# A change to a kernel

A Trainium2 kernel in Tile. Each change is traced through the code before it is run; then its result is given, and at the end why.

## The inputs

From the reference program:

~~~python
kernel_name = 'mk_conv_attn_hybrid_d2_conv_nchw256_99c4c0'
~~~

The reference program's inputs, by name, type and shape:

~~~text
x: float32 [2, 256, 48, 48]
L0_conv_Wq: float32 [256, 256]
L0_conv_bq: float32 [256]
L0_conv_Wk: float32 [256, 256]
L0_conv_bk: float32 [256]
L0_conv_Wv: float32 [256, 256]
L0_conv_bv: float32 [256]
L0_conv_Wp: float32 [64, 2]
L0_conv_bp: float32 [64]
L0_conv_Wfc: float32 [2304, 256]
L0_conv_w1: float32 [256, 1, 3, 3]
L0_conv_w2: float32 [256, 1, 3, 3]
L0_conv_rate1: float32 []
L0_conv_rate2: float32 []
L1_attn_W_in: float32 [1160, 256]
L1_attn_conv_w: float32 [640, 4]
L1_attn_conv_b: float32 [640]
L1_attn_dt_bias: float32 [8]
L1_attn_A_log: float32 [8]
L1_attn_Dp: float32 [8]
L1_attn_gnorm_w: float32 [512]
L1_attn_norm_w: float32 [256]
L1_attn_W_out: float32 [256, 512]
L1_ffn_Wg: float32 [256, 8]
L1_ffn_bg: float32 [8]
L1_ffn_W1: float32 [8, 256, 1024]
L1_ffn_b1: float32 [8, 1024]
L1_ffn_W2: float32 [8, 1024, 256]
L1_ffn_b2: float32 [8, 256]
~~~

## The kernel

This version passes the check below. Parts that the changes do not touch are left out, as marked.

~~~python
from contextlib import ExitStack
import numpy as np
import concourse.bass as bass
import concourse.tile as tile
from concourse import mybir
from concourse._compat import with_exitstack
F32 = mybir.dt.float32
I32 = mybir.dt.int32
AF = mybir.ActivationFunctionType
ALU = mybir.AluOpType
AX = mybir.AxisListType
P = 128
B, C, H, W = 2, 256, 48, 48
N = H * W
NH = C // P
HD = 64
PAD = 3
QR, QC = 8, 16
NRB, NCB = H // QR, W // QC
NKEY = (QR + 2 * PAD) * (QC + 2 * PAD)
NEG = -3.0e38
DI, DS, SH = 512, 64, 8
NK = DI // P
CONV = DI + 2 * DS
NM = CONV // P
TB = QR * W
NJ = TB // P
NBLK = N // TB
E, HID = 8, 1024
NHC = HID // P
# ... lines 31 to 34 left out
RW = C + 4
BIG = 2 * P
KBIG, KSML = NT // BIG, NT // P
EARLY = -((-2 * N + E * (BIG - 1)) // BIG)
NBIG = -((-2 * NT + E * (BIG - 1)) // BIG)
# ... lines 40 to 49 stand in the diff
    for _use in _uses.split():
        BANKS[_use] = _uses.split()[0], _n
def _columns(*parts):
    d, n = {}, 0
    for name, k in parts:
# ... lines 55 to 57 left out
_VEC, NVEC = _columns(
    ("bq", NH), ("bk", NH), ("bv", NH), ("bp", 1), ("wp", 2), ("w1", NH * 9), ("w2", NH * 9), ("norm_w", NH),
    ("gnorm_w", NK), ("conv_w", NM * 4), ("conv_b", NM), ("Dp", NK),
)
_ROW, NROW = _columns(("dt_bias", SH), ("A_log", SH), ("bg", E), ("rate1", 1), ("rate2", 1))
_CST, NCST = _columns(
    ("ident", P), ("le", P), ("lt", P), ("group", P), ("lin", W), ("rank", E), ("tri", E * E), ("base", E),
    ("eid", E), ("kbig", E * KBIG), ("ksml", E * KSML), ("iota", NBIG), ("tok", NJ),
)
def bcast(ap, axis, shape):
# ... lines 68 to 100 stand in the diff
        self.ctx, self.tc, self.nc = ctx, tc, tc.nc
        self.ins, self.out = ins, out
    def pool(self, name, bufs, ctx=None, **kw):
        return (ctx or self.ctx).enter_context(self.tc.tile_pool(name=name, bufs=bufs, **kw))
    def bank(self, use):
        tag, n = BANKS[use]
        return self.ps.tile([P, 512], F32, tag=tag, name=tag, bufs=n)
    def setup(self):
        nc, ins = self.nc, self.ins
        self.ps = self.pool("ps", 1, space=bass.MemoryType.PSUM)
# ... lines 111 to 114 left out
        nc.sync.dma_start(cst, ins["cst"])
        vec = const.tile([P, NVEC], F32, name="vec")
        nc.sync.dma_start(vec, ins["vec"])
        row = const.tile([P, NROW], F32, name="row")
        nc.sync.dma_start(row, ins["row"].to_broadcast([P, NROW]))
        self.c = {k: cst[:, a:b] for k, (a, b) in _CST.items()}
        self.v = {k: vec[:, a:b] for k, (a, b) in _VEC.items()}
        self.r = {k: row[:, a:b] for k, (a, b) in _ROW.items()}
# ... lines 123 to 126 left out
        nc.vector.memset(self.ones, 1.0)
    def rsqrt(self, out, in_, eps, scale=1.0):
        nc = self.nc
        k = in_.shape[-1]
# ... lines 131 to 139 stand in the diff
            k = piece.shape[0]
            self.nc.tensor.transpose(ps[: piece.shape[-1], n : n + k], piece, self.ident[:k, :k])
            n += k
    def layer0_setup(self, ctx):
        nc, ins, v, r = self.nc, self.ins, self.v, self.r
        wts = self.pool("l0w", 1, ctx)
        w = {}
        for k in ("Wq", "Wk", "Wv"):
            w[k] = wts.tile([P, NH, C], F32, name=k)
            nc.sync.dma_start(w[k], ins[k].rearrange("(h p) o -> p h o", p=P))
        new = lambda name, shape: wts.tile(shape, F32, name=name)
        bq8, bkp, rbv = (new(k, [P, NH]) for k in ("bq8", "bkp", "rbv"))
# ... lines 152 to 154 left out
        w2r = new("w2r", [P, NH * 9])
        nc.vector.tensor_scalar(w2r, v["w2"], r["rate2"], None, ALU.mult)
        pec, per = new("pec", [P, W]), new("per", [P, H])
        nc.vector.tensor_scalar(pec, self.c["lin"], v["wp"][:, 0:1], None, ALU.mult)
        nc.vector.tensor_scalar(per, self.c["lin"], v["wp"][:, 1:2], None, ALU.mult)
        if PE_TAPS:
            diag = new("diag", [P, NH, PE_TAPS, P])
            for h in range(NH):
                for i, k in enumerate(TAPS[:PE_TAPS]):
                    nc.gpsimd.tensor_scalar(diag[:, h, i, :], self.ident, v["w1"][:, 9 * h + k : 9 * h + k + 1], None, ALU.mult)
            w["diag"] = diag
        self.l0 = dict(w, bq8=bq8, bkp=bkp, rbv=rbv, w2r=w2r, pec=pec, per=per)
# ... lines 167 to 172 stand in the diff
        for h in range(NH):
            x = xn[:, h, :]
            nc.sync.dma_start(x, self.ins["x"][b, h * P : (h + 1) * P, :])
            st = self.small.tile([P, 6, 6], F32, tag="gst", name="gst", bufs=2)
            for i in range(6):
                nc.vector.bn_stats(st[:, i, :], x[:, i * 384 : (i + 1) * 384])
            mv = self.small.tile([P, 2], F32, tag="gmv", name="gmv")
            nc.vector.bn_aggr(mv, st)
            ps = self.bank("keys")
            nc.tensor.matmul(ps[:, 0:1], lhsT=self.c["group"], rhs=mv[:, 0:1], start=True, stop=True)
            mean = self.small.tile([P, 1], F32, tag="gmean", name="gmean")
            nc.vector.tensor_copy(mean, ps[:, 0:1])
            d = self.small.tile([P, 1], F32, tag="gd", name="gd")
            nc.vector.tensor_sub(d, mv[:, 0:1], mean)
            vd = self.small.tile([P, 1], F32, tag="gvd", name="gvd")
            nc.vector.scalar_tensor_tensor(vd, d, d, mv[:, 1:2], ALU.mult, ALU.add)
            ps = self.bank("keys")
            nc.tensor.matmul(ps[:, 0:1], lhsT=self.c["group"], rhs=vd, start=True, stop=True)
            rstd = self.small.tile([P, 1], F32, tag="grstd", name="grstd")
            self.rsqrt(rstd, ps[:, 0:1], 1e-5)
            nc.vector.tensor_scalar(x, x, mean, rstd, ALU.subtract, ALU.mult)
            yield
        self.xn = xn
# ... lines 196 to 210 stand in the diff
        cols = slice(rb * TB, (rb + 1) * TB)
        val = self.att.tile([P, NJ, C], F32, tag="v", name="v", bufs=1)
        for j in range(NJ):
            ps = self.bank("keys")
            tok = slice(rb * TB + j * P, rb * TB + (j + 1) * P)
            self.project(ps[:, :C], lambda k: xn[:, k, tok], lambda k: l0["Wv"][:, k, :])
            nc.scalar.copy(val[:, j, :], ps[:, :C])
        nc.sync.dma_start(self.values[b][cols, :].rearrange("(j p) c -> p j c", p=P), val)
# ... lines 219 to 236 stand in the diff
        cols = slice(rb * TB, (rb + 1) * TB)
        for h in range(NH):
            ps = self.bank("keys")
            self.project(ps[:, :TB], lambda k: l0["Wq"][:, k, h * P : (h + 1) * P], lambda k: xn[:, k, cols])
            nc.scalar.activation(
                q[:, h].rearrange("p b (r c) -> p r b c", r=QR), ps[:, :TB].rearrange("p (r b c) -> p r b c", r=QR, b=NCB),
# ... lines 243 to 251 stand in the diff
            if PE_TAPS:
# ... lines 253 to 262 stand in the diff
                src, dst = grid(xn[:, h, :], H)[:, ri, ci], own[:, ro, co]
                w = self.v["w1"][:, 9 * h + k : 9 * h + k + 1]
                if i == 0 and PE_TAPS:
# ... lines 266 to 270 left out
                if i % 2 == 0:
                    yield
            nc.scalar.activation(own, own, AF.Relu)
# ... lines 274 to 279 stand in the diff
                x = grid(row["res"][:, h, :], QR)[:, ro, co]
                self.nc.vector.scalar_tensor_tensor(
                    x, row["hid"][:, h, ri.start - rb * QR + 1 : ri.stop - rb * QR + 1, ci], self.l0["w2r"][:, 9 * h + k : 9 * h + k + 1], x,
# ... lines 283 to 307 stand in the diff
                ps = self.bank("att")
                nc.tensor.matmul(
                    ps[:, :nkey], lhsT=row["q"][rows, h, cb, :],
                    rhs=key[rows, h, r0 - rb * QR + PAD : r1 - rb * QR + PAD, c0:c1], start=True, stop=True,
                )
                nc.vector.tensor_tensor_reduce(
                    prob[:, j, :nkey], ps[:, :nkey], mask[:, :nkey], 1.0, NEG, ALU.add, ALU.max, top[:, j : j + 1]
# ... lines 315 to 317 left out
            for j in range(2):
                nc.scalar.activation(
                    prob[:, j, :nkey], prob[:, j, :nkey], AF.Exp, bias=ntop[:, j : j + 1], accum_out=den[:, j : j + 1]
# ... lines 321 to 323 left out
            for j in range(2):
                nc.scalar.activation(prob[:, j, :nkey], prob[:, j, :nkey], AF.Copy, scale=rden[:, j : j + 1])
            yield
            pt = att.tile([P, 2, 3, P], F32, tag="pt", name="pt")
            for j in range(2):
                ps = self.bank("att")
                for i, (k0, nk) in enumerate(chunks):
                    nc.tensor.transpose(ps[:nk, i * P : (i + 1) * P], prob[:, j, k0 : k0 + nk], self.ident)
                nc.scalar.copy(pt[:step, j, : nch - 1, :].rearrange("p i q -> p (i q)"), ps[:step, : (nch - 1) * P])
                nc.scalar.copy(pt[:last, j, nch - 1, :], ps[:last, (nch - 1) * P : nch * P])
            yield
            po = self.bank("av")
            for i, (k0, nk) in enumerate(chunks):
                for j in range(2):
                    a = 2 * h + j
                    nc.tensor.matmul(
                        po[j * HD : (j + 1) * HD, :P], lhsT=val[:nk, i, a * HD : (a + 1) * HD], rhs=pt[:nk, j, i, :],
                        start=i == 0, stop=i == nch - 1,
                    )
            x = grid(row["res"][:, h, :], QR)[:, :, cb * QC : (cb + 1) * QC]
# ... lines 344 to 360 stand in the diff
                if 0 <= rb - 1 < NRB:
                    streams.append(self.layer0_queries(rb - 1, rows[b]))
                if rb == NRB and b + 1 < B:
                    streams[-1] = chain(streams[-1], self.group_norm(b + 1))
                if 0 <= rb < NRB:
# ... lines 366 to 373 stand in the diff
        new = lambda name, shape: wts.tile(shape, F32, name=name)
        win = new("win", [P, NH, DI + CONV])
        nc.sync.dma_start(win, ins["W_in"][:, : DI + CONV].rearrange("(h p) o -> p h o", p=P))
        wdg = new("wdg", [P, NH, SH + E])
        nc.sync.dma_start(wdg[:, :, :SH], ins["W_in"][:, DI + CONV :].rearrange("(h p) o -> p h o", p=P))
        nc.sync.dma_start(wdg[:, :, SH:], ins["Wg"].rearrange("(h p) o -> p h o", p=P))
        wout = new("wout", [P, NK, C + E])
        nc.sync.dma_start(wout[:, :, :C], ins["W_out"].rearrange("(h p) o -> p h o", p=P))
# ... lines 382 to 384 left out
        dph = new("dph", [P, NK])
        nc.vector.tensor_scalar(dph, v["Dp"], 0.5, None, ALU.mult)
        with ExitStack() as tmp:
            wo = self.pool("wo", 1, tmp).tile([P, NH, DI], F32, name="wo")
            nc.sync.dma_start(wo, ins["W_outT"].rearrange("(h p) o -> p h o", p=P))
            ps = self.bank("front")
            for k in range(NK):
                self.project(
                    ps[:, k * E : (k + 1) * E], lambda h: wo[:, h, k * P : (k + 1) * P], lambda h: wdg[:, h, SH:]
                )
            self.project(ps[:, NK * E : (NK + 1) * E], lambda h: self.ones, lambda h: wdg[:, h, SH:])
            nc.vector.tensor_copy(wout[:, :, C:], ps[:, : NK * E].rearrange("p (k e) -> p k e", k=NK))
            sg = new("sg", [P, E])
            nc.vector.tensor_copy(sg, ps[:, NK * E : (NK + 1) * E])
        for k in range(NH):
            for w in (win[:, k, :], wdg[:, k, :SH]):
                nc.gpsimd.tensor_scalar(w, w, v["norm_w"][:, k : k + 1], None, ALU.mult)
        for k in range(NK):
            w = wout[:, k, :]
            nc.gpsimd.tensor_scalar(w, w, v["gnorm_w"][:, k : k + 1], None, ALU.mult)
        states = [new(f"state{i}", [P, NK, P]) for i in range(2)]
        for s in states:
            nc.gpsimd.memset(s, 0.0)
# ... lines 408 to 418 stand in the diff
        mv = small.tile([P, NJ, 2], F32, tag="lmv", name="lmv")
        for j in range(NJ):
            ps = self.bank("front")
            self.transposes(ps, [x[:, h, j * P : (j + 1) * P] for h in range(NH)])
            nc.scalar.copy(t[:, j, :], ps[:, :C])
# ... lines 424 to 437 left out
        tr = m.tile([P, NJ, C], F32, tag="tr", name="tr", bufs=3)
# ... lines 439 to 445 left out
        xnt = m.tile([P, NH, 3 + TB], F32, tag="xnt", name="xnt", bufs=3)
        if blk == 0:
            nc.gpsimd.memset(xnt[:, :, 0:3], 0.0)
        else:
            nc.gpsimd.tensor_copy(xnt[:, :, 0:3], self.xnt[b][:, :, TB:])
        self.xnt[b] = xnt
        for k in range(NH):
            ps = self.bank("front")
            self.transposes(ps, [t[:, j, k * P : (k + 1) * P] for j in range(NJ)])
            nc.scalar.copy(xnt[:, k, 3:], ps[:, :TB])
        yield
        pd = self.bank("front")
        for j in range(NJ):
            cols = slice(3 + j * P, 3 + (j + 1) * P)
            self.project(pd[:, j * 16 : (j + 1) * 16], lambda k: xnt[:, k, cols], lambda k: wdg[:, k, :])
# ... lines 461 to 464 left out
        ga = small.tile([P, NJ, E], F32, tag="ga", name="ga", bufs=3)
# ... lines 466 to 470 left out
        ps = self.bank("front")
# ... lines 472 to 474 left out
        nc.scalar.copy(flat(sums), ps[:, : NJ * SH])
        nc.vector.tensor_scalar(flat(a), ps[:, : NJ * SH], -1.0, None, ALU.mult)
        ps = self.bank("front")
        nc.tensor.transpose(ps[: NJ * SH, :P], flat(a), self.ident)
        cum = small.tile([NJ * SH, P], F32, tag="cum", name="cum")
        nc.vector.tensor_copy(cum, ps[: NJ * SH, :P])
        g = b * NBLK + blk
# ... lines 482 to 487 stand in the diff
        wc = self.v["conv_w"]
        cc = m.tile([P, TB], F32, tag="cc", name="cc")
        for i in (NM - 1, *range(NM - 1)):
            ps = self.bank("xbc")
            self.project(ps[:, : 3 + TB], lambda k: win[:, k, DI + i * P : DI + (i + 1) * P], lambda k: xnt[:, k, :])
            nc.scalar.activation(
                xc[:, i, :], ps[:, 3 : 3 + TB], AF.Identity, bias=self.v["conv_b"][:, i : i + 1],
                scale=wc[:, 4 * i + 3 : 4 * i + 4],
            )
            for k in range(3):
# ... lines 498 to 504 stand in the diff
            if i == NM - 1:
                for k in range(2):
                    nc.sync.dma_start(cc[k * DS : (k + 1) * DS, :], xc[DS:P, NM - 1, :])
        rows = m.tile([P, NJ, RW], F32, tag="rows", name="rows")
        gl = small.tile([P, NJ, E], F32, tag="gl", name="gl", bufs=3)
        block.update(
            xc=xc, cc=cc, gl=gl, rows=rows, mv2=small.tile([P, NJ, 2], F32, tag="mv2", name="mv2"),
            rs2=small.tile([P, NJ], F32, tag="rs2", name="rs2"),
        )
        yield
    def softplus(self, x):
# ... lines 516 to 522 left out
        nc.vector.tensor_sub(c, e, c)
        nc.vector.reciprocal(e, w)
        nc.vector.tensor_mul(c, c, e)
# ... lines 526 to 531 stand in the diff
        n = blk * NJ + j
        cols = slice(j * P, (j + 1) * P)
        hp = lambda ap: ap.rearrange("p (s q) -> p s q", s=SH)
        kq = lambda ap: ap.rearrange("p (k q) -> p k q", k=NK)
        row = m.tile([P, SH, P], F32, tag="row", name="row")
        nc.sync.dma_start(
# ... lines 538 to 544 stand in the diff
        end = small.tile([P, NK], F32, tag="end", name="end")
        nc.gpsimd.tensor_copy(end, ec[:, :, P - 1])
        mt = row
        for s in range(SH):
            nc.scalar.activation(mt[:, s, :], row[:, s, :], AF.Relu, bias=sums[:, j, s : s + 1])
        nc.scalar.activation(mt, mt, AF.Exp, scale=-1.0)
# ... lines 551 to 564 stand in the diff
        nc.vector.tensor_tensor(mt, mt, bcast(gm, 1, [P, SH, P]), ALU.mult)
        if n > 0:
            m2 = ec
            nc.gpsimd.tensor_tensor(m2, bcast(cc[:, cols], 1, [P, NK, P]), ec, ALU.mult)
        yield
        ps = self.bank("scan")
        for k in range(NK):
            self.project(
# ... lines 573 to 575 left out
        z = m.tile([P, DI], F32, tag="z", name="z")
        nc.scalar.activation(z, ps, AF.Tanh, scale=0.5)
# ... lines 578 to 580 left out
        pst = self.bank("scan")
        for k in range(2):
            nc.tensor.matmul(
                pst[k * DS : (k + 1) * DS, :C], lhsT=btt, rhs=hp(xw)[:, k::2, :], start=True, stop=True
            )
        new = self.state[b] = m.tile([P, NK, DS], F32, tag="state", name="state")
# ... lines 587 to 589 left out
        else:
            nc.vector.tensor_tensor(new, old, bcast(end, 2, [P, NK, DS]), ALU.mult)
            nc.vector.tensor_add(new, pst, new)
        for k in range(2):
            rows = slice(k * DS, (k + 1) * DS)
            nc.scalar.activation(l1["states"][n % 2][rows, :, rows], new[rows], AF.Copy, scale=0.5)
        py = self.bank("py")
        for s in range(SH):
            nc.tensor.matmul(
                py[s % 2 * HD : (s % 2 + 1) * HD, s // 2 * P : (s // 2 + 1) * P],
                lhsT=xd[:, s * HD : (s + 1) * HD], rhs=mt[:, s, :], start=s < 2, stop=n == 0 and s >= SH - 2,
            )
        yield
        if n > 0:
            for k in range(NK):
                nc.tensor.matmul(
                    py[:, k * P : (k + 1) * P], lhsT=l1["states"][(n - 1) % 2][:, k, :], rhs=m2[:, k, :],
                    start=False, stop=k == NK - 1,
                )
        y = m.tile([P, DI], F32, tag="y", name="y")
        for k in range(NK):
            nc.vector.scalar_tensor_tensor(
                kq(y)[:, k], xc[:, k, cols], l1["dph"][:, k : k + 1], kq(py)[:, k], ALU.mult, ALU.add
# ... lines 613 to 616 left out
    def mamba_tail(self, j, block):
        nc, l1, small, m = self.nc, self.l1, self.small, self.m
        y, g = block["y", j], block["g"]
        sq = m.tile([P, DI], F32, tag="z", name="sq")
        nc.scalar.activation(sq, y, AF.Square)
        nc.gpsimd.tensor_add(sq[:, :C], sq[:, :C], sq[:, C:])
        nc.gpsimd.tensor_add(sq[:, :P], sq[:, :P], sq[:, P:C])
        yield
        ps = self.bank("tail")
        for k in range(NK):
            nc.tensor.matmul(
                ps[:, : C + E], lhsT=y[:, k * P : (k + 1) * P], rhs=l1["wout"][:, k, :], start=k == 0, stop=k == NK - 1
            )
        nc.tensor.matmul(ps[:, C + E : C + E + 1], lhsT=sq[:, :P], rhs=self.ones[:, 0:1], start=True, stop=True)
        rg = small.tile([P, 1], F32, tag="rg", name="rg")
        self.rsqrt(rg, ps[:, C + E : C + E + 1], 1e-5, 1.0 / DI)
        h = block["tr"][:, j, :]
        nc.vector.scalar_tensor_tensor(h, ps[:, :C], rg, h, ALU.mult, ALU.add)
        nc.vector.scalar_tensor_tensor(
            block["gl"][:, j, :], ps[:, C : C + E], rg, block["ga"][:, j, :], ALU.mult, ALU.add
        )
        yield
        t0 = g * TB + j * P
        put = nc.sync.dma_start(self.out[t0 : t0 + P, :], h)
        self.alone(put, "sums", "no tile adds to these tokens yet")
        self.firsts.append(put.ins)
        st = small.tile([P, 6], F32, tag="lst2", name="lst2")
        mv, rs = block["mv2"][:, j, :], block["rs2"][:, j : j + 1]
        nc.vector.bn_stats(st, h)
        nc.vector.bn_aggr(mv, st)
        self.rsqrt(rs, mv[:, 1:2], 1e-5)
        nc.vector.tensor_scalar(block["rows"][:, j, :C], h, mv[:, 0:1], rs, ALU.subtract, ALU.mult)
        if j == NJ - 1:
            yield
            shape = [P, NJ, E]
            dm = small.tile([P, NJ], F32, tag="dm", name="dm")
            nc.vector.tensor_sub(dm, block["mean"][:, :, 0], block["mv2"][:, :, 0])
            lg = small.tile(shape, F32, tag="lg", name="lg")
            nc.vector.tensor_tensor(lg, bcast(dm, 2, shape), bcast(l1["sg"], 1, shape), ALU.mult)
            nc.vector.tensor_add(lg, lg, block["gl"])
            nc.vector.tensor_tensor(lg, lg, bcast(block["rs2"], 2, shape), ALU.mult)
            nc.vector.tensor_tensor(lg, lg, bcast(self.r["bg"], 1, shape), ALU.add)
# ... lines 659 to 684 stand in the diff
        rank = bcast(self.c["rank"], 1, shape)
        def first_max(name, x):
            top = small.tile([P, NJ], F32, tag=f"top{name}", name="top")
# ... lines 688 to 696 left out
        rest = small.tile(shape, F32, tag="rest", name="rest")
        nc.vector.scalar_tensor_tensor(rest, oh1, NEG, lg, ALU.mult, ALU.add)
        top2, oh2, _ = first_max("2", rest)
        both = small.tile(shape, F32, tag="both", name="both")
        nc.vector.tensor_add(both, oh1, oh2)
        ps = self.bank("tail")
# ... lines 703 to 705 left out
        before = small.tile([P, NJ + 1, E], F32, tag="before", name="before")
        nc.vector.tensor_copy(before[:, 0, :], self.base)
        for j in range(NJ):
            nc.vector.tensor_add(before[:, j + 1, :], before[:, j, :], ps[:, (NJ + j) * E : (NJ + j + 1) * E])
        self.base = before[:, NJ, :]
        place = small.tile(shape, F32, tag="place", name="place")
        nc.vector.tensor_tensor(
            place, before[:, :NJ, :], ps[:, 0 : NJ * E].rearrange("p (j e) -> p j e", j=NJ), ALU.add
        )
        slot = small.tile([P, 2, NJ], F32, tag="slot", name="slot")
        for i, oh in enumerate((oh1, oh2)):
            nc.vector.tensor_tensor(oh, oh, place, ALU.mult)
            nc.vector.tensor_reduce(slot[:, i, :], oh, AX.X, ALU.add)
        index = small.tile([P, 2, NJ], I32, tag="index", name="index")
        nc.vector.tensor_copy(index, slot)
# ... lines 721 to 726 left out
        nc.vector.tensor_copy(rows[:, :, C], s)
        nc.vector.tensor_mul(rows[:, :, C + 1], e, s)
        nc.vector.tensor_copy(rows[:, :, C + 2], pick1)
        nc.vector.tensor_scalar(rows[:, :, C + 3], self.c["tok"], float(g * TB), None, ALU.add)
        for j in range(NJ):
            for i in range(2):
                put = nc.gpsimd.indirect_dma_start(
                    self.xs, bass.IndirectOffsetOnAxis(ap=index[:, i, j : j + 1], axis=0), rows[:, j, :], None
                )
                self.alone(put, "rows", "no two rows go to one place, and none to one that is being read")
                self.puts.append(put.ins)
    def experts_setup(self):
        nc = self.nc
        self.xs = self.dram.tile([PADR + P, RW], F32, name="xs")
        put = nc.sync.dma_start(self.xs[PADR : PADR + P, :], self.ins["pad"])
        self.alone(put, "rows", "apart from all other rows")
        self.pads = [put.ins]
        put = nc.sync.dma_start(self.out[NT : NT + P, :], self.ins["pad"][:, :C])
        self.alone(put, "sums", "apart from all tokens")
        self.base = self.c["base"]
        self.puts, self.firsts, self.last = [], [put.ins], None
        self.used = self.const.tile([P, E], F32, name="used")
        nc.vector.memset(self.used, 0.0)
    def alone(self, put, group, reason):
        self.tc.declare_no_dep(put.ins, group=group, reason=reason)
        self.tc.add_to_no_dep_group(group, put.ins)
    def after(self, put, group, members, reason):
        for i in members:
            self.tc.add_manual_dep(
                put.ins, i.name, mybir.DependencyInfo(mybir.DependencyClass.Sync, mybir.DependencyReason.DATA),
                reason=reason,
            )
        self.tc.declare_no_dep(put.ins, group=group, keep=members, reason=reason)
        self.tc.add_to_no_dep_group(group, put.ins)
    def tables(self, ctx, big, sml):
# ... lines 762 to 772 left out
        def before(name, n):
# ... lines 774 to 778 left out
        def tiles(name, n, rows, start, m, spare):
# ... lines 780 to 794 left out
            first = new(name + "first", [P, m])
# ... lines 796 to 799 left out
            step = new(name + "step", [P, m])
# ... lines 801 to 819 left out
        if sml:
            rest, start = new("rest", [P, E]), new("start2", [P, E])
# ... lines 822 to 839 left out
    def experts(self, items):
        nc, ins = self.nc, self.ins
        sp, wp, hp = nc.sync, self.ew, self.eh
        def load(table, i, nb):
# ... lines 844 to 852 left out
            self.after(get, "rows", waits, "the rows, put there without an order")
            with self.tc.issue_after(get.ins):
                v = sp.value_load(reg[0:1, 1, i : i + 1], min_val=0, max_val=(E - 1) * P)
                self.last = sp.dma_start(w, ins["We"][bass.ds(v, P), :]).ins
            return w, xg, rank[:, i : i + 1], nb
        def run(w, xg, rank, nb):
            n = nb * P
            w1 = w[:, : NH * HID].rearrange("p (k o) -> p k o", k=NH)
            w2 = w[:, NH * HID : NH * HID + NHC * C].rearrange("p (k o) -> p k o", k=NHC)
            b1 = w[:, NH * HID + NHC * C : NH * HID + NHC * C + NHC]
            b2 = w[:, EW - C :]
            xt = hp.tile([P, NH, BIG], F32, tag="xt", name="xt")
            ps = self.bank("att")
            for k in range(NH):
# ... lines 867 to 870 left out
            nc.vector.tensor_copy(xt[:, :, :n], ps[:, : NH * n].rearrange("p (k q) -> p k q", k=NH))
# ... lines 872 to 879 left out
            hid = hp.tile([P, NHC, BIG], F32, tag="hid", name="hid")
            for c in range(NHC):
                ps = self.bank("att")
                for k in range(NH):
                    nc.tensor.matmul(
                        ps[:, :n], lhsT=w1[:, k, c * P : (c + 1) * P], rhs=xt[:, k, :n],
                        start=k == 0, stop=k == NH - 1,
                    )
                nc.scalar.activation(hid[:, c, :n], ps[:, :n], AF.Gelu, bias=b1[:, c : c + 1])
# ... lines 889 to 891 left out
            for i in range(nb):
                po = self.bank("po")[:, :C]
                for c in range(NHC):
                    nc.tensor.matmul(
                        po, lhsT=hid[:, c, i * P : (i + 1) * P], rhs=w2[:, c, :], start=c == 0, stop=c == NHC - 1
                    )
                y = hp.tile([P, C], F32, tag="y", name="y", bufs=4)
# ... lines 899 to 903 left out
                self.after(put, "sums", waits, "the tokens themselves, and the sums of the tile before")
                self.firsts.append(put.ins)
                yield
        before = iter(())
        for i, item in enumerate(items):
            t = run(*load(*item))
            for _ in range(4):
                next(t)
                yield
            yield from before
            yield i
            before = t
        yield from before
    def run(self):
        self.setup()
# ... lines 919 to 951 stand in the diff
            big, sml = self.tables(ffn, NBIG - EARLY, NSML)
            self.fill(ffn)
            n, order = NBIG - EARLY, []
# ... lines 955 to 961 stand in the diff
def _masks():
    def often(i, n, size, block):
        lo, hi = max(0, i * block - PAD), min(size, (i + 1) * block + PAD)
        m = np.zeros((block, hi - lo), np.float64)
        for q in range(block):
            for d in range(-PAD, PAD + 1):
# ... lines 968 to 971 left out
    out = np.zeros((9, P, NKEY), np.float32)
    for a, rb in enumerate((0, 1, NRB - 1)):
        for b, cb in enumerate((0, 1, NCB - 1)):
            r, c = often(rb, NRB, H, QR), often(cb, NCB, W, QC)
# ... lines 976 to 979 left out
def _constants():
# ... lines 981 to 983 left out
    parts = {
# ... lines 985 to 991 left out
    cst = np.concatenate([np.asarray(parts[k], np.float32) for k in _CST], axis=1)
    pad = np.zeros((P, RW), np.float32)
    pad[:, C + 3] = NT + i
    return {"cst": cst, "amask": _masks(), "pad": pad}
def _arrays(i):
    i = {k: np.asarray(a) for k, a in i.items()}
    l0 = lambda k: i["L0_conv_" + k]
    at = lambda k: i["L1_attn_" + k]
    ff = lambda k: i["L1_ffn_" + k]
    cols = lambda a: a.reshape(-1, P).T
    taps = lambda a, k: a.reshape(-1, P, k).transpose(1, 0, 2).reshape(P, -1)
    vec = {
        "bq": cols(l0("bq")), "bk": cols(l0("bk")), "bv": cols(l0("bv")), "bp": cols(np.tile(l0("bp"), 2)),
        "wp": np.tile(l0("Wp"), (2, 1)), "w1": taps(l0("w1"), 9), "w2": taps(l0("w2"), 9),
        "norm_w": cols(at("norm_w")), "gnorm_w": cols(at("gnorm_w")), "conv_w": taps(at("conv_w"), 4),
        "conv_b": cols(at("conv_b")), "Dp": cols(np.repeat(at("Dp"), HD)),
    }
    row = {
        "dt_bias": at("dt_bias"), "A_log": at("A_log"), "bg": ff("bg"),
        "rate1": l0("rate1").reshape(1), "rate2": l0("rate2").reshape(1),
    }
    byp = lambda a, k: a.reshape(E, k, P, -1).transpose(0, 2, 1, 3).reshape(E, P, -1)
    experts = np.concatenate(
        [byp(ff("W1"), NH), byp(ff("W2"), NHC), byp(ff("b1"), NHC), np.tile(ff("b2")[:, None, :], (1, P, 1))], axis=2
    )
    out = {
        "x": i["x"].reshape(B, C, N),
        "Wq": l0("Wq").T, "Wk": l0("Wk").T, "Wv": l0("Wv").T,
        "W_in": at("W_in").T, "W_out": at("W_out").T, "W_outT": at("W_out"),
        "Wg": ff("Wg"), "We": experts.reshape(E * P, EW),
        "vec": np.concatenate([vec[k] for k in _VEC], axis=1),
        "row": np.concatenate([row[k] for k in _ROW])[None, :],
# ... lines 1024 to 1026 left out
def kernel(**inputs):
# ... lines 1028 to 1031 left out
    ins = {
# ... lines 1033 to 1041 left out
~~~

## The check

Each version is built for the chip and then run in the instruction-level simulator with its race detector on. The run must end, and the outputs must be finite and agree with the reference within bounds. A version can fail by a data race, a semaphore race, a deadlock, NaN or inf, wrong values, a read of memory that it has not written, or a refusal by the build. The simulator fills memory that was never written with NaN and refuses most reads of bytes that still belong to an earlier tile. Tile gives a tile its slot at its first write; tiles of one tag take their slots in the order in which the code first writes them, while other ready work may be reordered; a deadlock over slots is found when the kernel is built. The race detector takes semaphore waits and drains, with what follows from them, as order. Queue order serves between TensorE's matmuls and transposes, except in the row-tile case below; on another engine it does not order a compute instruction's write after an earlier compute instruction's read, whatever the distance. It also counts as data races, when nothing orders them, two engines on one PSUM bank and 32-partition quadrant, reads included; two matmuls from different row tiles of one tiling mode into one bank and quadrant; and two Pool instructions in which different Q7 cores both read or both write the same 16 partitions, the cores being counted from each operand's start partition. A wait on an engine's compute instruction covers its earlier compute instructions. Most reads of SBUF or PSUM bytes last written under another tensor's name are refused, padding included.

## Change 1, to the kernel above

~~~diff
--- before.py
+++ after.py
@@ -40,10 +40,12 @@
 NSML = (2 * NT + E * (P - 1)) // P - 2 * NBIG
 EW = NH * HID + NHC * C + NHC + C
 TAPS = (4, 0, 3, 6, 2, 5, 8, 1, 7)
+NSTT = 6
 PE_TAPS = 3
 RESERVE = 3
-LEAD = 3
-AHEAD = 300, 0, 0, 0, 0
+LEAD = 4
+SLOTS = NBLK + 2
+EARLY1 = 2
 LAST = NRB + 1
 BANKS = {}
 for _n, _uses in ((2,"keys att"),(1,"po av conv"),(1,"front"),(1,"xbc"),(1,"scan"),(1,"py"),(1,"tail")):
@@ -68,33 +70,38 @@
     return ap.unsqueeze(axis).to_broadcast(shape)
 def grid(ap, r):
     return ap.rearrange("p (r c) -> p r c", r=r)
-def together(*streams):
-    streams = list(streams)
-    while streams:
-        for s in list(streams):
-            if next(s, StopIteration) is StopIteration:
-                streams.remove(s)
-        yield
-def chain(*streams):
-    for s in streams:
-        yield from s
-def part(stream):
-    for s in stream:
-        yield
-        if s is not None:
-            return
-def ahead(tc, stream, by):
-    while True:
-        tc.cur_priority -= by
-        try:
-            mark = next(stream)
-        except StopIteration:
-            return
-        finally:
-            tc.cur_priority += by
-        yield mark
-def drain(stream):
-    for _ in stream:
+class Steps:
+    def __init__(self, stream, n):
+        self.stream, self.n = iter(stream), n
+    def __iter__(self):
+        return self.stream
+def chain(*parts):
+    def steps():
+        for part in parts:
+            yield from part
+    return Steps(steps(), sum(part.n for part in parts))
+def merge(*parts):
+    def steps():
+        left = [[0, i, part] for i, part in enumerate(parts)]
+        while left:
+            p = min(left, key=lambda p: ((p[0] + 0.5) / max(p[2].n, 1), p[1]))
+            if next(p[2].stream, StopIteration) is StopIteration:
+                left.remove(p)
+            else:
+                p[0] += 1
+                yield
+    return Steps(steps(), sum(part.n for part in parts))
+def counted(n):
+    return lambda f: lambda *args: Steps(f(*args), n)
+def take(part, n):
+    def steps():
+        for _ in range(n):
+            if next(part.stream, StopIteration) is StopIteration:
+                return
+            yield
+    return Steps(steps(), n)
+def drain(part):
+    for _ in part:
         pass
 class Kernel:
     def __init__(self, ctx, tc, ins, out):
@@ -131,9 +138,17 @@
         t = self.small.tile([P, k], F32, tag=f"rs{k}", name="rs")
         nc.vector.tensor_scalar(t, in_, scale, eps, ALU.mult, ALU.add)
         nc.gpsimd.tensor_tensor(out, t, self.half[:, :k], ALU.pow)
-    def project(self, ps, lhs, rhs):
+    def project(self, ps, lhs, rhs, first=None):
         for k in range(NH):
-            self.nc.tensor.matmul(ps, lhsT=lhs(k), rhs=rhs(k), start=k == 0, stop=k == NH - 1)
+            i = self.nc.tensor.matmul(ps, lhsT=lhs(k), rhs=rhs(k), start=k == 0, stop=k == NH - 1)
+            if k == 0:
+                self.follow(i, first)
+    def follow(self, inst, first):
+        if first is not None:
+            self.tc.add_manual_dep(
+                inst.ins, first.ins.name, mybir.DependencyInfo(mybir.DependencyClass.Sync, mybir.DependencyReason.DATA),
+                reason="the tile that the results go to",
+            )
     def transposes(self, ps, pieces):
         n = 0
         for piece in pieces:
@@ -167,6 +182,7 @@
         self.values = [self.dram.tile([N, C], F32, name=f"values{b}") for b in range(B)]
         self.img = self.pool("img", 1, ctx)
         self.att = self.pool("att", 2, ctx)
+    @counted(NH)
     def group_norm(self, b):
         nc = self.nc
         xn = self.img.tile([P, NH, N], F32, tag="xn", name="xn")
@@ -196,15 +212,17 @@
     def ring(self, rows, name, rb, pad):
         tile_ = rows[rb][name] = self.img.tile([P, NH, QR + 2 * pad, W], F32, tag=name, name=name, bufs=3)
         above = rows[rb - 1][name] if rb > 0 else None
+        first = None
         if above is not None:
-            self.nc.scalar.copy(tile_[:, :, 0:pad, :], above[:, :, QR : QR + pad, :])
-        return tile_, above
+            first = self.nc.scalar.copy(tile_[:, :, 0:pad, :], above[:, :, QR : QR + pad, :])
+        return tile_, above, first
     def taps(self, rb, order=TAPS):
         for k in order:
             di, dj = k // 3 - 1, k % 3 - 1
             r0, r1 = max(rb * QR, -di), min((rb + 1) * QR, H - di)
             c0, c1 = max(0, -dj), min(W, W - dj)
             yield k, slice(r0 + di, r1 + di), slice(c0 + dj, c1 + dj), slice(r0 - rb * QR, r1 - rb * QR), slice(c0, c1)
+    @counted(2)
     def layer0_keys(self, b, rb, rows):
         nc, l0 = self.nc, self.l0
         xn = self.xn
@@ -219,18 +237,19 @@
         yield
         pe = self.att.tile([P, QR, W], F32, tag="pe", name="pe", bufs=1)
         shape = [P, QR, W]
-        key, above = self.ring(rows, "key", rb, PAD)
+        key, above, first = self.ring(rows, "key", rb, PAD)
         nc.gpsimd.tensor_tensor(
             pe, bcast(l0["pec"], 1, shape), bcast(l0["per"][:, rb * QR : (rb + 1) * QR], 2, shape), ALU.add
         )
         for h in range(NH):
             ps = self.bank("keys")
-            self.project(ps[:, :TB], lambda k: l0["Wk"][:, k, h * P : (h + 1) * P], lambda k: xn[:, k, cols])
+            self.project(ps[:, :TB], lambda k: l0["Wk"][:, k, h * P : (h + 1) * P], lambda k: xn[:, k, cols], first)
             own = key[:, h, PAD : PAD + QR, :]
             nc.vector.scalar_tensor_tensor(own, grid(ps[:, :TB], QR), l0["bkp"][:, h : h + 1], pe, ALU.add, ALU.add)
         if above is not None:
             nc.scalar.copy(above[:, :, PAD + QR :, :], key[:, :, PAD : 2 * PAD, :])
         yield
+    @counted(NH)
     def layer0_queries(self, rb, rows):
         nc, l0, xn = self.nc, self.l0, self.xn
         q = rows[rb]["q"] = self.att.tile([P, NH, NCB, P], F32, tag="q", name="q")
@@ -243,9 +262,10 @@
                 AF.Identity, bias=l0["bq8"][:, h : h + 1], scale=HD ** -0.5,
             )
             yield
+    @counted(2 * (NSTT // 2) + 1)
     def layer0_conv1(self, rb, rows):
         nc, xn = self.nc, self.xn
-        hid, above = self.ring(rows, "hid", rb, 1)
+        hid, above, first = self.ring(rows, "hid", rb, 1)
         for h in range(NH):
             own = hid[:, h, 1 : 1 + QR, :]
             base = None
@@ -253,10 +273,12 @@
                 ps = self.bank("conv")
                 base = grid(ps[:, :TB], QR)
                 for i, (k, ri, ci, ro, co) in enumerate(self.taps(rb, TAPS[:PE_TAPS])):
-                    nc.tensor.matmul(
+                    mm = nc.tensor.matmul(
                         base[:, ro, co], lhsT=self.l0["diag"][:, h, i, :], rhs=grid(xn[:, h, :], H)[:, ri, ci],
                         start=i == 0, stop=i == PE_TAPS - 1,
                     )
+                    if i == 0:
+                        self.follow(mm, first)
             side = (1, 7) if rb else (7, 1)
             rest = [k for k in TAPS[PE_TAPS:] if k not in side]
             for i, (k, ri, ci, ro, co) in enumerate(self.taps(rb, (*side, *rest) if PE_TAPS else TAPS)):
@@ -274,6 +296,7 @@
         if above is not None:
             nc.scalar.copy(above[:, :, 1 + QR :, :], hid[:, :, 1:2, :])
         yield
+    @counted(9)
     def layer0_conv2(self, b, rb, row):
         for k, ri, ci, ro, co in self.taps(rb):
             for h in range(NH):
@@ -283,25 +306,28 @@
                     ALU.mult, ALU.add,
                 )
             yield
-        self.nc.sync.dma_start(self.x[b][rb], row["res"])
-    def attend(self, b, rb, cb, row):
+    @counted(4)
+    def attend(self, b, rb, cb, row, h):
         nc, l0, att, key = self.nc, self.l0, self.att, row["key"]
         r0, r1 = max(0, rb * QR - PAD), min(H, (rb + 1) * QR + PAD)
         c0, c1 = max(0, cb * QC - PAD), min(W, (cb + 1) * QC + PAD)
         nc_, nkey = c1 - c0, (r1 - r0) * (c1 - c0)
         step = P // nc_ * nc_
         chunks = [(i, min(step, nkey - i)) for i in range(0, nkey, step)]
-        mask = att.tile([P, NKEY], F32, tag="mask", name="mask")
-        kind = lambda i, n: 0 if i == 0 else 2 if i == n - 1 else 1
-        nc.sync.dma_start(mask[:, :nkey], self.ins["amask"][kind(rb, NRB) * 3 + kind(cb, NCB), :, :nkey])
-        val = att.tile([P, 3, C], F32, tag="val", name="val")
-        values = self.values[b].rearrange("(r c) o -> r c o", r=H)
-        for i, (k0, nk) in enumerate(chunks):
-            a = r0 + k0 // nc_
-            nc.sync.dma_start(val[:nk, i, :], values[a : a + nk // nc_, c0:c1, :])
+        if h == 0:
+            mask = att.tile([P, NKEY], F32, tag="mask", name="mask")
+            kind = lambda i, n: 0 if i == 0 else 2 if i == n - 1 else 1
+            nc.sync.dma_start(mask[:, :nkey], self.ins["amask"][kind(rb, NRB) * 3 + kind(cb, NCB), :, :nkey])
+            val = att.tile([P, 3, C], F32, tag="val", name="val")
+            values = self.values[b].rearrange("(r c) o -> r c o", r=H)
+            for i, (k0, nk) in enumerate(chunks):
+                a = r0 + k0 // nc_
+                nc.sync.dma_start(val[:nk, i, :], values[a : a + nk // nc_, c0:c1, :])
+            row["mask", cb], row["val", cb] = mask, val
+        mask, val = row["mask", cb], row["val", cb]
         nch, last = len(chunks), chunks[-1][1]
-        for h in range(NH):
-            prob = att.tile([P, 2, NKEY], F32, tag="prob", name="prob", bufs=3)
+        if 1:
+            prob = att.tile([P, 2, NKEY], F32, tag="prob", name="prob", bufs=2)
             top, ntop, den, rden = (self.small.tile([P, 2], F32, tag=k, name=k) for k in ("top", "ntop", "den", "rden"))
             for j in range(2):
                 rows = slice(j * HD, (j + 1) * HD)
@@ -344,17 +370,28 @@
             nc.vector.scalar_tensor_tensor(x, grid(po[:, :P], QR), l0["rbv"][:, h : h + 1], x, ALU.add, ALU.add)
             yield
     def layer0_values(self, b, rb, row):
-        res = row["res"] = self.res.tile([P, NH, TB], F32, tag="res", name="res", bufs=3)
-        cols = slice(rb * TB, (rb + 1) * TB)
-        self.nc.sync.dma_start(res, self.ins["x"][b, :, cols].rearrange("(h p) n -> p h n", p=P))
-        yield from together(
-            self.attend(b, rb, 1, row), chain(self.attend(b, rb, 0, row), self.attend(b, rb, 2, row))
+        def start():
+            res = row["res"] = self.res.tile([P, NH, TB], F32, tag="res", name="res", bufs=3)
+            cols = slice(rb * TB, (rb + 1) * TB)
+            self.nc.sync.dma_start(res, self.ins["x"][b, :, cols].rearrange("(h p) n -> p h n", p=P))
+            yield
+        def end():
+            self.nc.sync.dma_start(self.x[b][rb], row["res"])
+            self.written.add((b, rb))
+            yield
+        att = lambda cb, h: self.attend(b, rb, cb, row, h)
+        before, self.rest = self.rest, chain(att(2, 1), Steps(end(), 1))
+        return chain(
+            Steps(start(), 1), merge(
+                self.layer0_conv2(b, rb, row),
+                chain(merge(before, att(0, 0)), merge(att(0, 1), att(1, 0)), merge(att(1, 1), att(2, 0))),
+            )
         )
-        yield from self.layer0_conv2(b, rb, row)
     def layer0_steps(self):
         rows = [[{} for _ in range(NRB)] for _ in range(B)]
-        yield from self.group_norm(0)
-        for step in range(LAST + NRB + 2):
+        out = []
+        self.rest = Steps((), 0)
+        for step in range(LAST + NRB + 3):
             streams = []
             for b in range(B):
                 rb = step - b * LAST
@@ -366,8 +403,12 @@
                     streams.append(chain(self.layer0_keys(b, rb, rows[b]), self.layer0_conv1(rb, rows[b])))
                 if 0 <= rb - 2 < NRB:
                     streams.append(self.layer0_values(b, rb - 2, rows[b][rb - 2]))
-            yield from together(*streams)
-            yield step
+                if rb - 2 == NRB:
+                    streams.append(self.rest)
+                    self.rest = Steps((), 0)
+            out.append(merge(*streams))
+        out[0] = chain(self.group_norm(0), out[0])
+        return out
     def mamba_setup(self):
         nc, ins, r, v = self.nc, self.ins, self.r, self.v
         wts = self.pool("l1w", 1)
@@ -408,11 +449,13 @@
         self.l1 = dict(win=win, wdg=wdg, wout=wout, na=na, dph=dph, sg=sg, states=states)
         self.cum = self.dram.tile([B * NBLK, NJ * SH, P], F32, name="cum")
         self.state, self.xnt = {}, {}
+    @counted(4)
     def mamba_norm(self, b, blk, block):
         nc, l1, small, m = self.nc, self.l1, self.small, self.m
         wdg = l1["wdg"]
         tiny = lambda name, n=NJ: small.tile([P, n], F32, tag=name, name=name)
         x = self.res.tile([P, NH, TB], F32, tag="x", name="x", bufs=1)
+        assert (b, blk) in self.written
         nc.sync.dma_start(x, self.x[b][blk])
         t = m.tile([P, NJ, C], F32, tag="t", name="t", bufs=1)
         st = small.tile([P, NJ, 6], F32, tag="lst", name="lst")
@@ -482,6 +525,7 @@
         nc.sync.dma_start(self.cum[g], cum)
         block.update(g=g, xnt=xnt, dt=dt, sums=sums, ga=ga, tr=tr, mean=mv)
         yield
+    @counted(NM + 1)
     def mamba_conv(self, block):
         nc, small, m, win, xnt = self.nc, self.small, self.m, self.l1["win"], block["xnt"]
         xc = m.tile([P, NM, TB], F32, tag="xc", name="xc")
@@ -498,7 +542,7 @@
                 nc.vector.scalar_tensor_tensor(
                     xc[:, i, :], ps[:, k : k + TB], wc[:, 4 * i + k : 4 * i + k + 1], xc[:, i, :], ALU.mult, ALU.add
                 )
-            th = m.tile([P, TB], F32, tag="th", name="th", bufs=1)
+            th = m.tile([P, TB], F32, tag="th", name="th", bufs=2)
             nc.scalar.activation(th, xc[:, i, :], AF.Tanh, scale=0.5)
             nc.vector.scalar_tensor_tensor(xc[:, i, :], th, 1.0, xc[:, i, :], ALU.add, ALU.mult)
             yield
@@ -526,6 +570,7 @@
         nc.scalar.activation(w, w, AF.Ln)
         nc.vector.tensor_add(w, w, c)
         nc.vector.scalar_tensor_tensor(x, x, 0.0, w, ALU.max, ALU.add)
+    @counted(5)
     def scan_chunk(self, b, blk, j, block):
         nc, small, l1, m = self.nc, self.small, self.l1, self.m
         xnt, xc, cc, sums = (block[k] for k in ("xnt", "xc", "cc", "sums"))
@@ -538,7 +583,7 @@
             row.rearrange("p s t -> p (s t)"),
             self.cum[block["g"], j * SH : (j + 1) * SH, :].rearrange("s t -> (s t)").unsqueeze(0).to_broadcast([P, SH * P]),
         )
-        ec = m.tile([P, NK, P], F32, tag="ec", name="ec")
+        ec = m.tile([P, NK, P], F32, tag="ec", name="ec", bufs=1)
         for k in range(2):
             rows = slice(k * DS, (k + 1) * DS)
             nc.scalar.activation(ec[rows], row[rows, k::2, :], AF.Exp, scale=-1.0)
@@ -551,14 +596,14 @@
         pg = self.bank("scan")
         nc.tensor.matmul(pg[:, 0:P], lhsT=xc[0:DS, NM - 1, cols], rhs=cc[0:DS, cols], start=True, stop=True)
         nc.tensor.transpose(pg[:, P : P + DS], xc[0:DS, NM - 1, cols], self.ident[:DS, :DS])
-        gm = m.tile([P, P], F32, tag="gm", name="gm")
+        gm = m.tile([P, P], F32, tag="gm", name="gm", bufs=1)
         nc.vector.scalar_tensor_tensor(gm, pg[:, 0:P], 0.25, self.c["le"], ALU.mult, ALU.mult)
-        btt = m.tile([P, DS], F32, tag="btt", name="btt")
+        btt = m.tile([P, DS], F32, tag="btt", name="btt", bufs=1)
         nc.scalar.activation(btt, pg[:, P : P + DS], AF.Copy, scale=0.5)
         yield
         ps = self.bank("scan")
         self.transposes(ps, [xc[:, k, cols] for k in range(NK)])
-        xd = m.tile([P, DI], F32, tag="xd", name="xd")
+        xd = m.tile([P, DI], F32, tag="xd", name="xd", bufs=1)
         nc.vector.tensor_tensor(hp(xd), hp(ps), bcast(block["dt"][:, j, :], 2, [P, SH, HD]), ALU.mult)
         xw = m.tile([P, DI], F32, tag="xw", name="xw", bufs=1)
         nc.gpsimd.tensor_tensor(hp(xw), hp(xd), mt[:, :, P - 1 : P].to_broadcast([P, SH, HD]), ALU.mult)
@@ -659,26 +704,22 @@
             self.gate(g, lg, block["rows"])
         yield
     def mamba_steps(self, b):
-        blocks, tail = [{} for _ in range(NBLK)], iter(())
+        blocks, tail, out = [{"g": b * NBLK + blk} for blk in range(NBLK)], Steps((), 0), []
         for step in range(NBLK + 2):
-            def scan(blk, tail):
-                for j in range(NJ):
-                    yield from together(ahead(self.tc, self.scan_chunk(b, blk, j, blocks[blk]), AHEAD[0]), ahead(self.tc, tail, AHEAD[1]))
-                    tail = self.mamba_tail(j, blocks[blk])
-                self.tail = tail
             streams = []
             if step >= 2:
-                streams.append(scan(step - 2, tail))
+                scans = []
+                for j in range(NJ):
+                    scans.append(merge(self.scan_chunk(b, step - 2, j, blocks[step - 2]), tail))
+                    tail = Steps(self.mamba_tail(j, blocks[step - 2]), 3 + (j == NJ - 1))
+                streams.append(chain(*scans))
             if 1 <= step <= NBLK:
-                streams.append(ahead(self.tc, self.mamba_conv(blocks[step - 1]), AHEAD[2]))
+                streams.append(self.mamba_conv(blocks[step - 1]))
             if step < NBLK:
-                streams.append(ahead(self.tc, self.mamba_norm(b, step, blocks[step]), AHEAD[3]))
-            yield from together(*streams)
-            if step >= 2:
-                tail = self.tail
-            if step == NBLK + 1:
-                yield from tail
-            yield step
+                streams.append(self.mamba_norm(b, step, blocks[step]))
+            out.append(merge(*streams))
+        out.append(tail)
+        return out
     def gate(self, g, lg, rows):
         nc, small = self.nc, self.small
         shape = [P, NJ, E]
@@ -919,33 +960,27 @@
         self.mamba_setup()
         self.experts_setup()
         self.x = [self.dram.tile([NBLK, P, NH, TB], F32, name=f"x{b}") for b in range(B)]
-        self.res = self.pool("res", 4)
+        self.res, self.written = self.pool("res", 4), set()
         with ExitStack() as l1:
             self.m = self.pool("m", 2, l1)
             mambas = [self.mamba_steps(b) for b in range(B)]
             with ExitStack() as l0:
                 self.layer0_setup(l0)
                 steps = self.layer0_steps()
-                lead, slots = LEAD, NBLK + 2
-                for _ in range(lead):
-                    drain(part(steps))
-                total, done = LAST + NRB + 2 - lead, 0
-                for slot in range(slots):
-                    n = -((slot + 1) * -total // slots) - done
-                    done += n
-                    streams = [part(mambas[0])]
-                    if n:
-                        streams.append(chain(*[part(steps) for _ in range(n)]))
-                    if slot >= slots - 2:
-                        streams.append(part(mambas[1]))
-                    drain(together(*streams))
+                drain(chain(*steps[:LEAD]))
+                rest = steps[LEAD:]
+                cut = lambda i: len(rest) * i // SLOTS
+                for i in range(SLOTS):
+                    streams = [mambas[0][i], chain(*rest[cut(i) : cut(i + 1)])]
+                    if i >= SLOTS - EARLY1:
+                        streams.append(mambas[1][i - SLOTS + EARLY1])
+                    drain(merge(*streams))
             with ExitStack() as ffn:
+                drain(mambas[0][-1])
                 self.experts_pools(ffn, 2)
                 table, = self.tables(ffn, EARLY, 0)
-                tiles = ahead(self.tc, self.experts([(table, i, 2) for i in range(EARLY)]), AHEAD[4])
-                for blk in range(NBLK):
-                    n = (blk + 1) * (EARLY - RESERVE) // NBLK - blk * (EARLY - RESERVE) // NBLK
-                    drain(together(part(mambas[1]), chain(*[part(tiles) for _ in range(n)])))
+                tiles = Steps(self.experts([(table, i, 2) for i in range(EARLY)]), EARLY * 7)
+                drain(merge(take(tiles, 7 * (EARLY - RESERVE)), chain(*mambas[1][EARLY1:])))
                 drain(tiles)
         with ExitStack() as ffn:
             self.experts_pools(ffn, 3)
@@ -955,7 +990,7 @@
             for i in range(n):
                 order.append((big, i, 2))
                 order += [(sml, k, 1) for k in range(i * NSML // n, (i + 1) * NSML // n)]
-            drain(self.experts(order))
+            drain(Steps(self.experts(order), 1))
 @with_exitstack
 def tile_kernel(ctx, tc, ins, out):
     Kernel(ctx, tc, ins, out).run()
~~~

### Trace

1. The diff, hunk by hunk.
   - Constants: LEAD 3 to 4, SLOTS = 8, EARLY1 = 2, NSTT = 6; AHEAD goes.
   - Helpers: together/part/ahead become counted `Steps`, `chain`, `merge`, `take`.
   - `project`/`follow`: a Sync edge from a group's first matmul to the ring copy; `ring` returns that copy (tags key and hid, 3 slots).
   - `attend`: one head per call; mask and val kept in `row`; prob 3 to 2 slots.
   - `layer0_values`: conv2 is merged with attention; att(2,1) and the store to `self.x` move to the next step through `self.rest`.
   - `layer0_steps`: returns a list of 16 parts.
   - Mamba: `written` assert; th 1 to 2 slots; ec, gm, btt, xd 2 to 1; `mamba_steps` returns 9 parts.
   - `run`: new slot loop, and `mambas[0][-1]` drained in the ffn scope.

2. Python mechanics. `counted` wraps a plain lambda, so it binds as a method. The generator bodies run lazily, but `layer0_values` runs when the list is built. `self.rest` is thus swapped in list order: rows 0..5 of b=0 at steps 2..7, the last rest taken at step 8 (`rb - 2 == NRB`), and b=1 starts at step 9 with `Steps((), 0)`. For b=1 the last rest falls at step 15, the last of `range(7 + 6 + 3)`. No part is used twice. `merge` leaves only when every part is exhausted, so code after a last yield, such as `self.xn = xn`, runs.

3. Is `self.x[b][blk]` stored before mamba_norm loads it? Row r of b=0 is stored in step r+3, row r of b=1 in step r+10. LEAD covers steps 0..3. With 12 left, cut gives 0,1,3,4,6,7,9,10,12: slot 0 has step 4, slot 1 steps 5-6, slot 2 step 7, slot 3 steps 8-9, slot 4 step 10, slot 5 steps 11-12, slot 6 step 13, slot 7 steps 14-15. Norm(0,0) needs step 3: lead. Norm(0,1) in slot 1 needs step 4: slot 0. Norm(0,5) in slot 5 needs step 8: slot 3. Norm(1,0) in slot 6 needs step 10; norm(1,1) in slot 7 needs step 11. All are emitted earlier, so the assert holds and the DRAM dependency is traced.

4. Key ring with three slots. At step s, key(s) takes the slot of key(s-3), while the delayed att(2,1) of row s-3 reads key(s-3) in this same step. Could the two wait on each other? "keys" and "att" share one PSUM tag of two slots, first written in code order. The projection now waits for the ring copy (`self.follow(i, first)`), the copy waits for key(s-3), and that waits for att(2,1)'s logits matmul. If the logits' `self.bank("att")` came later in the code, this would be a cycle.

5. Hand run of `merge` for s=3. The keys+conv1 part has n = 2+7 = 9, so its ring half runs at 1.5/9 = 0.167. Values has n = 1+9+9+8+8 = 35, so six of its pieces, (k+0.5)/35 up to 0.157, come first. Piece 0 is `start`. The next five split between conv2 (n=9; 0.056, 0.167) and the attention chain (n=25; 0.02, 0.06, 0.10, 0.14): four go to attention. Inside merge(before n=5, att(0,0) n=4) the first is `before` at 0.1. The logits therefore precede the projection's PSUM tiles and the cycle does not form. Steps 4, 5 and 10..12 have the same numbers.

6. Batch boundary. Step 7 writes key(1,0) over key(0,3), last read at step 6. Step 8's key(1,1) replaces key(0,4), last read at step 7. Step 9's key(1,2) replaces key(0,5), last read by the rest at step 8. Ordered.

7. q with two slots: queries(s-1) needs the slot of q(s-3), read by the same delayed logits. Its first piece is at 0.25, and at step 6, with group_norm chained (n=4), at 0.125. Four values pieces precede 0.125: start, attention, conv2, attention. The first attention piece is `before`. That closes q.

8. hid: conv2(s-3) is emitted whole in step s-1, before hid(s). The conv matmul follows the ring copy, which waits only for vector and scalar work already emitted. Conv2(s-2) reads a bottom pad written by conv1(s-1), one step earlier. The conv bank's read at tap 0 comes before that piece's yield, so it is not held across an "av" piece.

9. Two-slot mask/val. cb2 of the previous row and cb0 are live together; att(1,0) takes cb2's slot after `before` is exhausted; att(2,0) takes cb0's after att(0,1). Prob: no more than two attends are open, and each third starts after both end. Neither prob nor mask needs a third slot. `row["mask", cb]` is set by head 0 before head 1 in each chain, and val's chunks are loaded under the same tile.

10. res: three slots, lifetime two steps. `start` precedes the merge, conv2 ends in its step, and `end()` follows att(2,1) in the chain, so the store sees every addition. The additions in another order change rounding only.

11. xn has one slot: group_norm(1) follows queries(0,5) in one chain at step 6; keys and conv1 of row 5 were step 5. The readers are all earlier in the code.

12. Single-slot ec, gm, btt, xd: scan chunks are chained and no scan of b=1 runs before `mambas[1][2]`. ec is also m2, read by the py matmuls of its own chunk; the next chunk's first write is later in code and waits for release. Shared z tag: sq comes at tail position 0.125 or so, z in the third scan piece at 0.5; neither is held by something that needs the other.

13. The tr tag with 3 slots: norm(k+3) needs tr(k), read by the final tail in the same mamba step. The tail uses bank "tail" and needs nothing from norm, so norm waits and the tail proceeds. Slots 6 and 7 keep this cadence: norm(1,0) and norm(1,1) replace blocks 3 and 4 of b=0.

14. Tails: counts 3 and 4 match the printed yields. The last tail of b=0, with its gate, is drained before `self.tables(ffn, EARLY, 0)`, so puts, firsts and `self.base` are complete for b=0. b=1's tail is in `mambas[1][EARLY1:]`. EARLY is 11, and `take` stops after 56 pieces; `drain(tiles)` finishes. The experts' hidden `waits` lines are not in the diff.

15. Space: th adds 1536 bytes; ec, gm, btt, xd free 4864; prob frees 2464. No growth. The follow edge runs from a PE instruction to an earlier ScalarE one, through the call `after` already uses; it adds only order. PSUM evacuations stay on ScalarE/VectorE, which the Trainium skill's PSUM page permits.

16. Weighing. No missing write, unordered access or operand fault was found. The riskiest access is the delayed att(2,1) read of key(s-3) against the ring's reuse; the merge positions, up to 0.157 for the first six pieces of values against 0.167 for the projection, put it first. Remaining risk is a slot cycle in the hidden lines. The forecast is a pass.

Verdict before the run: it passes the check (chance of passing: 82 in 100).

### Result

The version passed the check.

## Why change 1 passed

A near version produced NaN or inf:

~~~text
NonfiniteError: x0_129 has 98304 nan elements, 100%
~~~

From that version to this one:

~~~diff
--- before.py
+++ after.py
@@ -44,5 +44,5 @@
 PE_TAPS = 3
 RESERVE = 3
-LEAD = 3
+LEAD = 4
 SLOTS = NBLK + 2
 EARLY1 = 2
@@ -378,4 +378,5 @@
         def end():
             self.nc.sync.dma_start(self.x[b][rb], row["res"])
+            self.written.add((b, rb))
             yield
         att = lambda cb, h: self.attend(b, rb, cb, row, h)
@@ -455,4 +456,5 @@
         tiny = lambda name, n=NJ: small.tile([P, n], F32, tag=name, name=name)
         x = self.res.tile([P, NH, TB], F32, tag="x", name="x", bufs=1)
+        assert (b, blk) in self.written
         nc.sync.dma_start(x, self.x[b][blk])
         t = m.tile([P, NJ, C], F32, tag="t", name="t", bufs=1)
@@ -959,5 +961,5 @@
         self.experts_setup()
         self.x = [self.dram.tile([NBLK, P, NH, TB], F32, name=f"x{b}") for b in range(B)]
-        self.res = self.pool("res", 4)
+        self.res, self.written = self.pool("res", 4), set()
         with ExitStack() as l1:
             self.m = self.pool("m", 2, l1)
~~~

The most fragile place is the DRAM hand-over from layer 0 to the mamba part. The change moves the store of row r into the following step: `end()` hangs behind att(2,1) in `self.rest`, so row 0 of batch 0 is stored in step 3. `mamba_norm(0, 0)` is emitted in slot 0.

With `LEAD = 4`, `drain(chain(*steps[:LEAD]))` emits steps 0 to 3 first, and every later row is also stored at least one slot before its load.

With `LEAD = 3`, step 3 is merged with that norm in slot 0. Norm's first piece lies at 0.5/4 = 0.125. `end()` is the ninth of 25 attention pieces, at 8.5/25 = 0.34, so the load comes first in the code. Tile cannot make a read wait for a write that the code issues later. The load read unwritten DRAM, which the simulator fills with NaN.

The message fits: 98304 = 128 × 2 × 384 is one block of a tile named `x0`, all of it NaN. It names no instruction, so the load as reader is likely. `assert (b, blk) in self.written` only turns such an order into a build stop. The rule that memory never written holds NaN comes from the check; the emission order comes from the code.

On a chip. No chip run of this version is shown, and a pass in the simulator leaves that open.

The trace in hindsight. The forecast was right. Step 3 decided it: it places each store in step r+3 or r+10, recounts the cuts 0,1,3,4,6,7,9,10,12, and finds every store a slot or more ahead of its load. Step 16 ranks the key ring above this hand-over as the riskiest access, although the near version broke at the hand-over. The pass settles the doubt in step 16 about a slot cycle in hidden lines, for the build only. Step 5 needs only the logits, which stand before the first yield of `attend`; of the four yields that `@counted(4)` declares there, three are printed. Step 14 leaves the experts' `waits` unseen.

To carry over. When a change delays a DRAM store into a later generator step and merges producer and consumer streams, list for each block the step that emits the store and the slot that emits the load, starting with the first block after the lead.
